# A change to a kernel

A Trainium2 kernel in raw Bass. Each change is traced through the code before it is run; then its result is given, and at the end why.

## The inputs

From the reference program:

~~~python
kernel_name = 'mk_conv_seq_d2_conv_nchw1024_r4_e644af'
~~~

The reference program's inputs, by name, type and shape:

~~~text
x: float32 [4, 256, 16, 16]
L0_conv_w1: float32 [64, 256, 1, 1]
L0_conv_gn1_scale: float32 [64]
L0_conv_gn1_bias: float32 [64]
L0_conv_w_off: float32 [27, 64, 3, 3]
L0_conv_b_off: float32 [27]
L0_conv_w2: float32 [64, 64, 3, 3]
L0_conv_gn2_scale: float32 [64]
L0_conv_gn2_bias: float32 [64]
L0_conv_w3: float32 [256, 64, 1, 1]
L0_conv_gn3_scale: float32 [256]
L0_conv_gn3_bias: float32 [256]
L1_conv_w1: float32 [64, 256, 1, 1]
L1_conv_peg_w: float32 [64, 1, 3, 3]
L1_conv_peg_b: float32 [64]
L1_conv_w2: float32 [64, 64, 3, 3]
L1_conv_w3: float32 [256, 64, 1, 1]
L1_conv_bn1_g: float32 [64]
L1_conv_bn1_b: float32 [64]
L1_conv_bn1_m: float32 [64]
L1_conv_bn1_v: float32 [64]
L1_conv_bn2_g: float32 [64]
L1_conv_bn2_b: float32 [64]
L1_conv_bn2_m: float32 [64]
L1_conv_bn2_v: float32 [64]
L1_conv_bn3_g: float32 [256]
L1_conv_bn3_b: float32 [256]
L1_conv_bn3_m: float32 [256]
L1_conv_bn3_v: float32 [256]
~~~

## The kernel

This version passes the check below.

~~~python
from contextlib import ExitStack
import concourse.bass as bass
from concourse import mybir
P = 128
B, C, H, W = 4, 256, 16, 16
HALVES = 2
B2 = B // HALVES
N = H * W
CB = 64
TAPS = 9
OFF = 3 * TAPS
OFF_ROWS = 32
CH = C // P
PIX = B2 * N
NQ = N // P
T = B2 * NQ
ROWS_Q = H // NQ
PER_SLOT = 3
SLOT_OF = (1, 2, 0)
TURNS = TAPS // PER_SLOT
TAPS_A = 5
BANK = 512
V_MAIN = BANK // CB
UNITS = T * HALVES
ROOT_AT, NORMALISE_AT = 20, 22
WHOLE = UNITS - HALVES
THIRDS = tuple((i, j) for i in range(WHOLE) for j in range(TURNS)) + tuple(
    (WHOLE + h, j) for j in range(TURNS) for h in range(HALVES))
def third_after(t, k):
    return THIRDS.index((HALVES * t + 1, k // PER_SLOT)) + 1
def products_before(i, j):
    return i + 1 if i < WHOLE else WHOLE + HALVES * j + i - WHOLE + 1
HP, WP = H + 2, W + 2
EPS = 1e-5
QMAX = float(2 ** 15 - 1)
LEAST_MAX = 1e-12
ROUND = 1.5 * 2.0 ** 23
QUOTS = 3
SQRT2 = 1.4142135623730951
LEAST_POWER = 2.0 ** -14
F32 = mybir.dt.float32
BF16 = mybir.dt.bfloat16
I32 = mybir.dt.int32
U8 = mybir.dt.uint8
I8 = mybir.dt.int8
ALU = mybir.AluOpType
ACT = mybir.ActivationFunctionType
AX_X = mybir.AxisListType.X
(V_GN1S, V_GN1B, V_GN2S, V_GN2B, V_GN3S, V_GN3B, V_PEGB, V_BOFF, V_BNG, V_BNB, V_BNM, V_BNV) = (
    0, 1, 2, 3, 4, 8, 12, 13, 14, 18, 22, 26)
V_COLS = 30
Q_W1, Q_PEG, Q_W2, Q_W3 = 0, CH * CB, CH * CB + TAPS, CH * CB + TAPS + TAPS * CB
Q_COLS = Q_W3 + C
C_FOLD, C_COORD, C_ID, C_AVG8, C_DEV8 = 0, CB, CB + H, CB + H + P, CB + H + 2 * P
C_COLS = C_DEV8 + P
PIECES = ((0, 0, 0, 1), (0, 0, 1, 1), (1, 0, 0, 2), (0, 1, 0, 2), (1, 1, 0, 2))
IDLE = (7, 2, 3, 4, 8, 5, 1, 7, 7, 5, 0, 6, 0, 6, 0, 2, 0, 3)
def build(nc, x, first, pairs, consts, woff, grid, w2, w3, wq, out):
    with ExitStack() as ctx:
        def sb(name, shape, dt=F32):
            return ctx.enter_context(nc.sbuf_tensor(name, shape, dt))
        def ps(name, shape):
            return ctx.enter_context(nc.psum_tensor(name, shape, F32))
        def sem(name):
            return ctx.enter_context(nc.semaphore(name))
        x_sb = sb("x_sb", [P, CH, B2, HALVES, N])
        first_sb = sb("first_sb", [P, CH * CB + V_COLS])
        w1_sb = first_sb[:, 0:CH * CB].rearrange("p (c o) -> p c o", c=CH)
        vec = first_sb[:, CH * CB:CH * CB + V_COLS]
        consts_sb = sb("consts_sb", [P, C_COLS])
        pairs_sb = sb("pairs_sb", [P, 2 * P])
        avg2, dev2 = pairs_sb[:, 0:P], pairs_sb[:, P:2 * P]
        ident = consts_sb[:, C_ID:C_ID + P]
        avg8 = consts_sb[:, C_AVG8:C_AVG8 + P]
        dev8 = consts_sb[:, C_DEV8:C_DEV8 + P]
        fold = consts_sb[:, C_FOLD:C_FOLD + CB]
        coord = consts_sb[:, C_COORD:C_COORD + H]
        woff_sb = sb("woff_sb", [P, TAPS, CB])
        grid_sb = sb("grid_sb", [CB, PIX])
        w2_sb = sb("w2_sb", [P, TAPS * CB])
        w3_sb = sb("w3_sb", [P, HALVES, C])
        wq_sb = sb("wq_sb", [P, Q_COLS])
        wq_mag = sb("wq_mag", [P, Q_COLS])
        wq_sign = sb("wq_sign", [P, Q_COLS])
        wqb = sb("wqb", [P, Q_COLS], BF16)
        w1q = sb("w1q", [P, CH * CB])
        w3q = sb("w3q", [P, C])
        pegq = sb("pegq", [P, TAPS, CB], BF16)
        feat = sb("feat", [P, B2, HP, WP])
        feat_flat = sb("feat_flat", [P, PIX])
        om_sb = sb("om_sb", [P, PIX])
        omt_sb = sb("omt_sb", [P, B2, NQ, HALVES, OFF_ROWS])
        mask = sb("mask", [P, B2, NQ, HALVES, TAPS])
        hats = sb("hats", [P, T, HALVES, 2, TAPS, H])
        g_rows = [sb(f"g_rows{i}", [P, TAPS, H, W]) for i in range(3)]
        g_cols = [[sb(f"g_cols{t}{h}", [P, TAPS * NQ, P]) for h in range(HALVES)] for t in range(T)]
        v_sb = sb("v_sb", [P, B, NQ, TAPS, CB])
        feat2 = sb("feat2", [P, B2, N])
        spent = [g_cols[0][h][:].rearrange("p k n -> p (k n)") for h in range(HALVES)]
        SIZE = CH * PIX * HALVES
        def pieces(t):
            return t.rearrange("p (c b h n) -> p c b h n", c=CH, b=B2, h=HALVES)
        y0 = pieces(spent[0][:, 0:SIZE])
        act = sb("act", [P, B2, N])
        quot, res = (pieces(g_cols[1][h][:].rearrange("p k n -> p (k n)")[:, 0:SIZE]) for h in range(HALVES))
        pads = [sb(f"pad{i}", [P, B2, HALVES, HP, WP], BF16) for i in range(2)]
        raw = sb("raw", [P, B2, N])
        zeros = sb("zeros", [P, P], BF16)
        zero_sb = sb("zero_sb", [P, 1])
        one_sb = sb("one_sb", [P, 1])
        minus_round = sb("minus_round", [P, 1])
        plus_round = sb("plus_round", [P, 1])
        eps_sb = sb("eps_sb", [P, 1])
        stats = sb("stats", [P, B2, 4, 6])
        mv = sb("mv", [P, B2, 4, 2])
        var = sb("var", [P, B2, 4])
        dev_sb = sb("dev_sb", [P, B2, 4])
        std = sb("std", [P, B2, 4])
        rstd = sb("rstd", [P, B2, 4])
        gn_scale = sb("gn_scale", [P, B2, 4])
        mean_gamma = sb("mean_gamma", [P, B2, 4])
        gn_bias = sb("gn_bias", [P, B2, 4])
        bn_std = sb("bn_std", [P, 4])
        bn_inv = sb("bn_inv", [P, 4])
        bn_off = sb("bn_off", [P, 4])
        piece_max = sb("piece_max", [P, B2, 4])
        mx = sb("mx", [P, 5, B2])
        unused = sb("unused", [P, B2 * P])
        least_scale = sb("least_scale", [P, 1])
        first_max = sb("first_max", [P, 5])
        first_scale = sb("first_scale", [P, 5])
        q_inv = sb("q_inv", [P, 5])
        q_scale = sb("q_scale", [P, 5])
        q_floor = sb("q_floor", [P, 1])
        bn_minus = sb("bn_minus", [P, 2])
        bn_mul = sb("bn_mul", [P, 4])
        slot = [ps(f"slot{i}", [P, 2 * BANK]) for i in range(3)]
        both_acc = ps("acc", [P, B2 * BANK])
        acc = [both_acc[:, BANK * b2:BANK * b2 + BANK] for b2 in range(B2)]
        small = [slot[2][:, BANK * b2:BANK * b2 + BANK] for b2 in range(B2)]
        first_in, pairs_in, consts_in, woff_in, grid_in, w2_in, w3_in, wq_in, stored = (
            sem(n) for n in ("first_in", "pairs_in", "consts_in", "woff_in", "grid_in", "w2_in", "w3_in", "wq_in", "stored"))
        x_in = [[sem(f"x_in{b2}{c}") for c in range(CH)] for b2 in range(B2)]
        zeros_ready = sem("zeros_ready")
        pads_zero = sem("pads_zero")
        bn_var_ready = sem("bn_var_ready")
        bn_std_ready = sem("bn_std_ready")
        conv1_done = sem("conv1_done")
        mv_ready = sem("mv_ready")
        sums_done = sem("sums_done")
        sq_ready = sem("sq_ready")
        sq_done = sem("sq_done")
        mean_done = sem("mean_done")
        var_ready = sem("var_ready")
        std_ready = sem("std_ready")
        gn_ready = sem("gn_ready")
        feat_ready = sem("feat_ready")
        flat_ready = sem("flat_ready")
        om_done = sem("om_done")
        om_ready = sem("om_ready")
        om_rest_ready = sem("om_rest_ready")
        omt_done = sem("omt_done")
        omt_ready = sem("omt_ready")
        mask_ready = sem("mask_ready")
        diff_ready = sem("diff_ready")
        abs_ready = sem("abs_ready")
        hats_made = sem("hats_made")
        relu1_ready = sem("relu1_ready")
        hats_ready = sem("hats_ready")
        v_done = sem("v_done")
        v_ready = sem("v_ready")
        g_ready = sem("g_ready")
        turned = sem("turned")
        g_copied = sem("g_copied")
        sampled = sem("sampled")
        feat2_ready = sem("feat2_ready")
        conv3_done = sem("conv3_done")
        norm3_ready = sem("norm3_ready")
        half_read = sem("half_read")
        sign_ready = sem("sign_ready")
        wq_ready = sem("wq_ready")
        placed = sem("placed")
        max_ready = sem("max_ready")
        max_spread = sem("max_spread")
        relu_ready = sem("relu_ready")
        quot_ready = sem("quot_ready")
        quot_by_act = sem("quot_by_act")
        inv_ready = sem("inv_ready")
        whole_by_act = sem("whole_by_act")
        whole_by_dve = sem("whole_by_dve")
        lo_ready = sem("lo_ready")
        hi_ready = sem("hi_ready")
        qconv_done = sem("qconv_done")
        raw_ready = sem("raw_ready")
        act_ready = sem("act_ready")
        sum_ready = sem("sum_ready")
        half_ready = sem("half_ready")
        res_ready = sem("res_ready")
        chain = sem("dve_chain")
        block = ctx.enter_context(nc.Block())
        def window(tile, b2, k):
            dy, dx = k // 3, k % 3
            return tile[:, b2, dy:dy + H, dx:dx + W]
        def inner(tile, b2):
            return tile[:, b2, 1:1 + H, 1:1 + W]
        def image(t):
            return t.rearrange("p (y x) -> p y x", y=H)
        def conv3_out(c, h, b2):
            if b2 == 1 and c == 0:
                return acc[h][:, 0:N]
            bank = c * (1 - b2)
            return slot[h][:, BANK * bank:BANK * bank + N]
        def vars_of(b2):
            return small[0][:, 16:20] if b2 == 0 else slot[1][:, BANK:BANK + 4]
        def sums_of(n, b2):
            return acc[0][:, N:N + 8] if n == 3 else small[b2][:, 0:8]
        SPREADS = (0, 1, 3, 4, 5)
        def spread_of(n, b2):
            return small[0][:, P + P * b2:2 * P + P * b2]
        def last_out(c, b2):
            return ((slot[0], slot[1]), (both_acc, slot[2]))[b2][c][:].rearrange("p (h n) -> p h n", h=HALVES)[:, :, 0:N]
        def rows(h):
            return slice(CB * h, CB * h + CB)
        def flat(t):
            return t.rearrange("p h n -> p (h n)")
        x_v = x.rearrange("(h b) (c p) n -> b c p h n", h=HALVES, c=CH)
        out_v = out.rearrange("(h b) (c p) n -> b c p h n", h=HALVES, c=CH)
        @block.sync
        def _(sp):
            sp.dma_start(first_sb[:], first).then_inc(first_in, 16)
            sp.dma_start(x_sb[:, 1, 0], x_v[0, 1]).then_inc(x_in[0][1], 16)
            sp.dma_start(pairs_sb[:], pairs).then_inc(pairs_in, 16)
            for c in range(CH):
                sp.dma_start(x_sb[:, c, 1], x_v[1, c]).then_inc(x_in[1][c], 16)
            sp.dma_start(woff_sb[:], woff).then_inc(woff_in, 16)
            sp.dma_start(grid_sb[:], grid).then_inc(grid_in, 16)
            sp.dma_start(consts_sb[:], consts).then_inc(consts_in, 16)
            sp.dma_start(w2_sb[:], w2).then_inc(w2_in, 16)
            sp.dma_start(wq_sb[:], wq).then_inc(wq_in, 16)
            sp.dma_start(w3_sb[:], w3).then_inc(w3_in, 16)
            for i, (c, b2, h, n) in enumerate(PIECES):
                sp.wait_ge(res_ready, i + 1)
                if i == len(PIECES) - 1:
                    sp.wait_ge(half_ready, 1)
                sp.dma_start(out_v[b2, c, :, h:h + n], res[:, c, b2, h:h + n]).then_inc(stored, 16)
            sp.wait_ge(stored, 16 * len(PIECES))
        @block.gpsimd
        def _(pool):
            nc.gpsimd.memset(feat[:], 0.0).then_inc(pads_zero, 1)
            for t in pads:
                nc.gpsimd.memset(t[:], 0.0).then_inc(pads_zero, 1)
            for b2 in range(B2):
                pool.wait_ge(feat_ready, b2 + 1)
                nc.gpsimd.tensor_copy(image(feat_flat[:, N * b2:N * b2 + N]), inner(feat, b2)).then_inc(flat_ready, 1)
            pool.wait_ge(wq_ready, 1)
            nc.gpsimd.tensor_tensor(
                pegq[:], fold.unsqueeze(1).to_broadcast([P, TAPS, CB]),
                wqb[:, Q_PEG:Q_PEG + TAPS].unsqueeze(2).to_broadcast([P, TAPS, CB]), ALU.mult).then_inc(placed, 1)
        @block.tensor
        def _(pe):
            def idle(n, bank):
                for _ in range(n):
                    nc.tensor.matmul(bank.rearrange("p (r n) -> p r n", n=P), zeros[:],
                                     zeros[:].unsqueeze(1).to_broadcast([P, BANK // P, P]), start=True, stop=True)
            spare = slot[1][:, BANK:2 * BANK]
            pe.wait_ge(zeros_ready, 1)
            idle(IDLE[0], spare)
            def conv1(b2):
                for c in range(CH):
                    pe.wait_ge(x_in[b2][c], 16)
                    for h in range(HALVES):
                        mm = nc.tensor.matmul(acc[b2][rows(h), 0:N], w1_sb[:, c, :], x_sb[:, c, b2, h, :],
                                              start=(c == 0), stop=(c == CH - 1))
                mm.then_inc(conv1_done, 1)
            def pair_sums(n, b2):
                pe.wait_ge(mv_ready, n)
                nc.tensor.matmul(sums_of(n, b2)[:, 0:2], avg2, mv[:, b2, 0, :], start=True, stop=True)
                nc.tensor.matmul(sums_of(n, b2)[:, 4:5], dev2, mv[:, b2, 0, 0:1], start=True, stop=True
                                 ).then_inc(sums_done, 1)
            pe.wait_ge(first_in, 16)
            conv1(0)
            idle(IDLE[1], spare)
            pe.wait_ge(pairs_in, 16)
            pair_sums(1, 0)
            conv1(1)
            def om_step(b2, s):
                for p in range(2):
                    k = s + TAPS_A * p
                    if k < TAPS:
                        mm = nc.tensor.matmul(slot[0][CB * p:CB * p + CB, BANK * b2:BANK * b2 + N],
                                              woff_sb[:, k, :], window(feat, b2, k), start=(s == 0),
                                              stop=(k in (TAPS_A - 1, TAPS - 1)))
                return mm
            def om_turn(b2):
                pe.wait_ge(om_ready, b2 + 1)
                pe.wait_ge(om_rest_ready, b2 + 1)
                for q in range(NQ):
                    at = N * b2 + P * q
                    mm = nc.tensor.matmul(slot[1][:, BANK * b2 + CB * q:BANK * b2 + CB * q + CB],
                                          om_sb[:, at:at + P], fold, start=True, stop=True)
                mm.then_inc(omt_done, 1)
            v_banks = [small[0], small[1], acc[0], acc[1]]
            def make_v(i):
                b2, q, h = i // 4, i // 2 % 2, i % 2
                pe.wait_ge(flat_ready, b2 + 1)
                if i >= 4:
                    pe.wait_ge(v_ready, i - 3)
                at = N * b2 + P * q
                lhs = feat_flat[rows(h), at:at + P]
                nc.tensor.matmul(v_banks[i % 4], lhs, w2_sb[rows(h), 0:BANK], start=True, stop=True
                                 ).then_inc(v_done, 1)
            def make_last_v(i):
                b2, q, h = i // 4, i // 2 % 2, i % 2
                at = BANK * h + CB * (i // 2)
                return nc.tensor.matmul(slot[0][:, at:at + CB], feat_flat[rows(h), N * b2 + P * q:N * b2 + P * q + P],
                                        w2_sb[rows(h), BANK:TAPS * CB], start=True, stop=True)
            pe.wait_ge(woff_in, 16)
            pe.wait_ge(feat_ready, 1)
            for s in range(TAPS_A):
                mm = om_step(0, s)
                if s == 1:
                    pair_sums(2, 1)
            mm.then_inc(om_done, 1)
            pe.wait_ge(w2_in, 16)
            make_v(0)
            pe.wait_ge(feat_ready, 2)
            for s in range(TAPS_A):
                mm = om_step(1, s)
                if s == 1:
                    pe.wait_ge(consts_in, 16)
                    om_turn(0)
            mm.then_inc(om_done, 1)
            for i in range(1, 4):
                make_v(i)
            om_turn(1)
            for i in range(4):
                make_last_v(i)
            for i in range(4, 2 * T):
                make_v(i)
                mm = make_last_v(i)
            mm.then_inc(v_done, 1)
            def turn(n):
                i, j = THIRDS[n]
                pe.wait_ge(g_ready, products_before(i, j))
                if n < TURNS:
                    pe.wait_ge(v_ready, (5, 6, 2 * T + 1)[n])
                else:
                    pe.wait_ge(g_copied, n - TURNS + 1)
                for k in range(PER_SLOT * j, PER_SLOT * j + PER_SLOT):
                    for q in range(NQ):
                        at = CB * (NQ * (k - PER_SLOT * j) + q)
                        for r in range(HALVES):
                            mm = nc.tensor.transpose(
                                slot[SLOT_OF[n % TURNS]][:, BANK * r + at:BANK * r + at + CB],
                                g_rows[i % 3][rows(r), k, ROWS_Q * q:ROWS_Q * q + ROWS_Q, :],
                                ident[rows(r), CB * r:CB * r + CB])
                mm.then_inc(turned, 1)
            def sample(t, first_tap, last_tap):
                b2, at = t // NQ, P * (t % NQ)
                for k in range(first_tap, last_tap + 1):
                    pe.wait_ge(g_copied, third_after(t, k))
                    for q in range(NQ):
                        for h in range(HALVES):
                            mm = nc.tensor.matmul(
                                acc[b2][rows(h), at:at + P], v_sb[:, B2 * h + b2, q, k, :],
                                g_cols[t][h][:, NQ * k + q, :],
                                start=(k == 0 and q == 0), stop=(k == TAPS - 1 and q == NQ - 1))
                return mm
            def turns(first, last):
                for n in range(first, last + 1):
                    turn(n)
            turns(0, 5)
            sample(0, 0, 4)
            turns(6, 8)
            sample(0, 5, 6)
            turns(9, 11)
            sample(0, 7, 8)
            sample(1, 0, 3)
            turns(12, 14)
            sample(1, 4, 6)
            turns(15, 17)
            sample(1, 7, 8).then_inc(sampled, 1)
            sample(2, 0, 3)
            turns(18, 20)
            pair_sums(3, 0)
            sample(2, 4, 6)
            turns(21, 23)
            sample(2, 7, 8)
            sample(3, 0, 1)
            def conv3(b2):
                pe.wait_ge(feat2_ready, b2 + 1)
                for c in range(CH):
                    if b2 == 1 and c == 1:
                        pe.wait_ge(norm3_ready, 2)
                    for h in range(HALVES):
                        mm = nc.tensor.matmul(conv3_out(c, h, b2), w3_sb[rows(h), h, P * c:P * c + P],
                                              feat2[rows(h), b2, :], start=True, stop=True)
                    mm.then_inc(conv3_done, 1)
            def eight_means(b2):
                pe.wait_ge(mv_ready, 4 + 2 * b2)
                if b2 == 0:
                    nc.tensor.matmul(small[b2][:, 8:12], avg8, mv[:, b2, :, 0], start=True, stop=True)
                mm = nc.tensor.matmul(small[b2][:, 12:16], dev8, mv[:, b2, :, 0], start=True, stop=True)
                if b2 == 1:
                    mm.then_inc(sums_done, 1)
                mm = nc.tensor.matmul(vars_of(b2), avg8, mv[:, b2, :, 1], start=True, stop=False,
                                      skip_group_check=True)
                if b2 == 0:
                    mm.then_inc(sums_done, 1)
            def eight_vars(b2):
                pe.wait_ge(sq_ready, b2 + 1)
                nc.tensor.matmul(vars_of(b2), avg8, dev_sb[:, b2, :], start=False, stop=True,
                                 skip_group_check=True
                                 ).then_inc(sq_done, 1)
                if b2 == 1:
                    nc.tensor.matmul(small[b2][:, 8:12], avg8, mv[:, b2, :, 0], start=True, stop=True
                                     ).then_inc(mean_done, 1)
            def spread_max(n, b2=0):
                biased = n >= 3
                if biased:
                    pe.wait_ge(raw_ready, B2 * (n - 2))
                else:
                    pe.wait_ge(max_ready, SPREADS[n] - (n == 2 and b2 == 0))
                nc.tensor.matmul(spread_of(n, b2), mx[:, n, (b2, B2 - 1)[biased]:(b2, B2 - 1)[biased] + 1].to_broadcast([P, P]), ident,
                                 start=not biased, stop=True, is_transpose=not biased,
                                 skip_group_check=True).then_inc(max_spread, 1)
            def spread_bias(n):
                pe.wait_ge(quot_ready, QUOTS + B2 * (n - 3) + 1)
                nc.tensor.matmul(spread_of(n, 0), bn_off[:, n - 3:n - 2].to_broadcast([P, P]), ident,
                                 start=True, stop=False, skip_group_check=True)
            pe.wait_ge(w3_in, 16)
            pe.wait_ge(g_copied, len(THIRDS))
            conv3(0)
            sample(3, 2, 8).then_inc(sampled, 1)
            eight_means(0)
            pair_sums(5, 1)
            idle(2, acc[0])
            eight_vars(0)
            idle(6, acc[0])
            conv3(1)
            pe.wait_ge(norm3_ready, 3)
            idle(IDLE[5], slot[0][:, BANK:2 * BANK])
            pe.wait_ge(half_read, 1)
            eight_means(1)
            idle(IDLE[6], slot[0][:, BANK:2 * BANK])
            eight_vars(1)
            idle(IDLE[7] + 4, slot[0][:, BANK:2 * BANK])
            spread_max(1)
            idle(IDLE[8], spare)
            for b2 in range(B2):
                for c in range(CH):
                    if b2 == c:
                        pe.wait_ge(whole_by_dve, b2 + 1)
                    else:
                        pe.wait_ge(whole_by_act, b2 + 1)
                    for h in range(HALVES):
                        mm = nc.tensor.matmul(acc[b2][rows(h), 0:N], w1q[:, CB * c:CB * c + CB],
                                              quot[:, c, b2, h, :], start=(c == 0), stop=(c == CH - 1))
                mm.then_inc(qconv_done, 1)
                if b2 == 1:
                    spread_max(2, 0)
                    idle(1, spare)
                    spread_max(2, 1)
            idle(IDLE[9], spare)
            def parts_ready(n, b2):
                pe.wait_ge(lo_ready, HALVES * (B2 * (n - 2) + b2 + 1))
                pe.wait_ge(hi_ready, HALVES * (B2 * (n - 2) + b2 + 1))
            def window_conv(weights, pad, n):
                spread_bias(n + 1)
                for b2 in range(B2):
                    parts_ready(n, b2)
                    for k in range(TAPS):
                        for h in range(HALVES):
                            mm = nc.tensor.matmul(acc[b2][rows(h), 0:N], weights(k), window(pad[:, b2], h, k),
                                                  start=(k == 0), stop=(k == TAPS - 1))
                    mm.then_inc(qconv_done, 1)
                spread_max(n + 1)
                idle(IDLE[11 + 2 * (n - 2)], spare)
            pe.wait_ge(placed, 1)
            window_conv(lambda k: pegq[:, k, :], pads[0], 2)
            window_conv(lambda k: wqb[:, Q_W2 + CB * k:Q_W2 + CB * k + CB], pads[1], 3)
            for b2 in range(B2):
                if b2 == 0:
                    pe.wait_ge(whole_by_dve, 3)
                else:
                    pe.wait_ge(whole_by_act, 3)
                for c in range(CH):
                    for h in range(HALVES):
                        mm = nc.tensor.matmul(last_out(c, b2)[:, h, :], w3q[rows(h), P * c:P * c + P],
                                              quot[:, 0, 0].rearrange("p b n -> p (b n)")[rows(h), N * b2:N * b2 + N],
                                              start=True, stop=True)
                    mm.then_inc(qconv_done, 1)
        @block.scalar
        def _(a):
            a.dma_start(x_sb[:, 0, 0], x_v[0, 0]).then_inc(x_in[0][0], 16)
            nc.scalar.preload_act_table(ACT.Sqrt)
            a.wait_ge(bn_var_ready, 1)
            nc.scalar.activation(bn_std[:], bn_std[:], ACT.Sqrt).then_inc(bn_std_ready, 1)
            def root(done, b2):
                a.wait_ge(var_ready, done)
                nc.scalar.activation(std[:, b2, 0:1], var[:, b2, 0:1], ACT.Sqrt, bias=eps_sb[:, 0:1]
                                     ).then_inc(std_ready, 1)
            def normalise(done, b2, dst, src, ready):
                a.wait_ge(gn_ready, 2 * done)
                nc.scalar.activation(dst, src, ACT.Relu, bias=gn_bias[:, b2, 0:1], scale=gn_scale[:, b2, 0:1]
                                     ).then_inc(ready, 1)
            root(1, 0)
            a.wait_ge(pads_zero, 1)
            normalise(1, 0, inner(feat, 0), image(acc[0][:, 0:N]), feat_ready)
            root(2, 1)
            normalise(2, 1, inner(feat, 1), image(acc[1][:, 0:N]), feat_ready)
            def copy_om_rest(b2):
                a.wait_ge(om_done, b2 + 1)
                nc.scalar.activation(om_sb[CB:P, N * b2:N * b2 + N], slot[0][CB:P, BANK * b2:BANK * b2 + N],
                                     ACT.Copy).then_inc(om_rest_ready, 1)
            def make_mask(b2):
                a.wait_ge(omt_ready, b2 + 1)
                nc.scalar.activation(mask[:, b2], omt_sb[:, b2, :, :, 2 * TAPS:OFF], ACT.Sigmoid
                                     ).then_inc(mask_ready, 1)
            def copy_omt(b2):
                a.wait_ge(omt_done, b2 + 1)
                nc.scalar.activation(omt_sb[:, b2].rearrange("p q h o -> p (q h o)"),
                                     slot[1][:, BANK * b2:BANK * b2 + NQ * CB], ACT.Copy).then_inc(omt_ready, 1)
                make_mask(b2)
            def distance(t):
                a.wait_ge(diff_ready, t - 1)
                v = hats[:, t].rearrange("p h a k y -> p (h a k y)")
                nc.scalar.activation(v, v, ACT.Abs).then_inc(abs_ready, 1)
                a.wait_ge(abs_ready, t - 1)
                nc.scalar.activation(v, v, ACT.Relu, bias=one_sb[:, 0:1], scale=-1.0).then_inc(relu1_ready, 1)
            v_banks = [small[0], small[1], acc[0], acc[1]]
            def copy_v(i):
                b2, q, h = i // 4, i // 2 % 2, i % 2
                a.wait_ge(v_done, i + 1)
                nc.scalar.activation(v_sb[:, B2 * h + b2, q, 0:V_MAIN, :].rearrange("p k o -> p (k o)"),
                                     v_banks[i % 4], ACT.Copy).then_inc(v_ready, 1)
            copy_om_rest(0)
            nc.scalar.preload_act_table(ACT.Sigmoid)
            make_mask(0)
            copy_om_rest(1)
            for i in range(2 * T):
                copy_v(i)
                if i == 3:
                    copy_omt(1)
            a.wait_ge(v_done, 2 * T + 1)
            for h in range(HALVES):
                last = nc.scalar.activation(v_sb[:, B2 * h:B2 * h + B2, :, V_MAIN, :],
                                            slot[0][:, BANK * h:BANK * h + T * CB].rearrange(
                                                "p (b q o) -> p b q o", b=B2, q=NQ), ACT.Copy)
            last.then_inc(v_ready, 1)
            def copy_g(n):
                i, j = THIRDS[n]
                per = PER_SLOT * NQ
                a.wait_ge(turned, n + 1)
                src = slot[SLOT_OF[n % TURNS]][:].rearrange("p (r n) -> p r n", r=HALVES)[:, :, 0:per * CB]
                dst = g_cols[i // HALVES][i % HALVES][:, per * j:per * j + per, :]
                nc.scalar.activation(dst.rearrange("p k (r n) -> p k r n", r=HALVES),
                                     src.rearrange("p r (k n) -> p k r n", k=per), ACT.Copy).then_inc(g_copied, 1)
            for n in range(len(THIRDS)):
                copy_g(n)
                if n == 8:
                    distance(2)
                if n == 11:
                    distance(3)
                    nc.scalar.preload_act_table(ACT.Sqrt)
                if n == 14:
                    a.wait_ge(wq_in, 16)
                    nc.scalar.activation(wq_sign[:], wq_sb[:], ACT.Sign).then_inc(sign_ready, 1)
                if n == ROOT_AT:
                    root(3, 0)
                if n == NORMALISE_AT:
                    normalise(3, 0, feat2[:, 0, :], acc[0][:, 0:N], feat2_ready)
            def norm3(b2, pieces3=(0, 1, 2)):
                a.wait_ge(gn_ready, 2 * (5 + b2))
                for i in pieces3:
                    c, h = i // HALVES, i % HALVES
                    nc.scalar.activation(y0[:, c, b2, h, :], conv3_out(c, h, b2),
                                         ACT.Identity, bias=gn_bias[:, b2, i:i + 1], scale=gn_scale[:, b2, i:i + 1]
                                         ).then_inc(norm3_ready, 1)
            def relu0(b2):
                a.wait_ge(sum_ready, 4 * b2 + 4)
                nc.scalar.activation(flat(y0[:, 0, b2]), flat(y0[:, 0, b2]), ACT.Relu).then_inc(relu_ready, 1)
            def square4(b2):
                a.wait_ge(sums_done, 4 + 2 * b2)
                nc.scalar.activation(dev_sb[:, b2, :], small[b2][:, 12:16], ACT.Square).then_inc(sq_ready, 1)
            def root4(b2):
                a.wait_ge(sq_done, b2 + 1)
                nc.scalar.activation(std[:, b2, :], vars_of(b2), ACT.Sqrt, bias=eps_sb[:, 0:1]
                                     ).then_inc(std_ready, 1)
            square4(0)
            root(4, 1)
            root4(0)
            normalise(4, 1, feat2[:, 1, :], acc[1][:, 0:N], feat2_ready)
            norm3(0)
            square4(1)
            root4(1)
            relu0(0)
            norm3(1)
            relu0(1)
            def high_part(dst, src, done):
                a.wait_ge(quot_ready, done)
                nc.scalar.activation(dst, src, ACT.Copy, scale=256.0).then_inc(hi_ready, 1)
            def byte(t, n, dt):
                return t.bitcast(dt).rearrange("p (n e) -> p n e", e=4)[:, :, n]
            def whole(t):
                nc.scalar.activation(t, t, ACT.Identity, bias=minus_round[:, 0:1]).then_inc(whole_by_act, 1)
            a.wait_ge(inv_ready, 1)
            by_act = flat(quot[:, 1, 0])
            nc.scalar.activation(by_act, flat(y0[:, 1, 0]), ACT.Identity, bias=plus_round[:, 0:1],
                                 scale=q_inv[:, 1:2]).then_inc(quot_by_act, 1)
            a.wait_ge(quot_by_act, 1)
            whole(by_act)
            a.wait_ge(quot_ready, 2)
            whole(flat(quot[:, 0, 1]))
            q2 = quot[:, 0, 0].rearrange("p b n -> p (b n)")
            def high_parts(n, dst):
                for b2 in range(B2):
                    for h in range(HALVES):
                        src = byte(q2[rows(h), N * b2:N * b2 + N], 1, I8)
                        high_part(dst(b2, h), image(src), QUOTS + B2 * (n - 2) + b2 + 1)
            a.wait_ge(pads_zero, 3)
            for n in (2, 3):
                high_parts(n, lambda b2, h: inner(pads[n - 2][CB:P, b2], h))
                for b2 in range(B2):
                    a.wait_ge(raw_ready, B2 * (n - 2) + b2 + 1)
                    nc.scalar.activation(act[:, b2, :], raw[:, b2, :], ACT.Relu, bias=bn_off[:, n - 2:n - 1]
                                         ).then_inc(act_ready, 1)
            a.wait_ge(quot_ready, QUOTS + 3 * B2)
            nc.scalar.activation(q2[:, N:2 * N], q2[:, N:2 * N], ACT.Identity, bias=minus_round[:, 0:1]
                                 ).then_inc(whole_by_act, 1)
            for i, (c, b2, h, n) in enumerate(PIECES):
                a.wait_ge(sum_ready, 4 * B2 + i + 1)
                if i == len(PIECES) - 1:
                    n = 1
                piece = flat(res[:, c, b2, h:h + n])
                nc.scalar.activation(piece, piece, ACT.Relu, bias=bn_off[:, 2 + c:3 + c]).then_inc(res_ready, 1)
        @block.vector
        def _(dve):
            count = [0]
            def settle(ins):
                count[0] += 1
                ins.then_inc(chain, 1)
                dve.wait_ge(chain, count[0])
            def before_next(ins):
                count[0] += 1
                ins.then_inc(chain, 1)
            tt, ts, stt = nc.vector.tensor_tensor, nc.vector.tensor_scalar, nc.vector.scalar_tensor_tensor
            nc.vector.memset(zeros[:], 0.0).then_inc(zeros_ready, 1)
            nc.vector.memset(eps_sb[:], EPS)
            nc.vector.memset(zero_sb[:], 0.0)
            nc.vector.memset(least_scale[:], LEAST_MAX / QMAX)
            nc.vector.memset(one_sb[:], 1.0)
            nc.vector.memset(minus_round[:], -ROUND)
            nc.vector.memset(plus_round[:], ROUND)
            dve.wait_ge(first_in, 16)
            ts(bn_std[:], vec[:, V_BNV:V_BNV + 4], EPS, None, ALU.add).then_inc(bn_var_ready, 1)
            def moments(b2):
                settle(nc.vector.bn_stats(stats[:, b2, 0, :], acc[b2][:, 0:N]))
                nc.vector.bn_aggr(mv[:, b2, 0, :], stats[:, b2, 0, :]).then_inc(mv_ready, 1)
            def pair_var(done, b2):
                dve.wait_ge(sums_done, done)
                sums = sums_of(done, b2)
                ts(var[:, b2, 0:1], sums[:, 4:5], sums[:, 4:5], sums[:, 1:2], ALU.mult, ALU.add
                   ).then_inc(var_ready, 1)
            def pair_scale(done, b2, gamma, beta):
                before_next(tt(mean_gamma[:, b2, 0:1], sums_of(done, b2)[:, 0:1], vec[:, gamma:gamma + 1], ALU.mult))
                dve.wait_ge(std_ready, min(done, 4))
                settle(nc.vector.reciprocal(rstd[:, b2, 0:1], std[:, b2, 0:1]))
                tt(gn_scale[:, b2, 0:1], rstd[:, b2, 0:1], vec[:, gamma:gamma + 1], ALU.mult).then_inc(gn_ready, 1)
                stt(gn_bias[:, b2, 0:1], mean_gamma[:, b2, 0:1], rstd[:, b2, 0:1], vec[:, beta:beta + 1], ALU.mult,
                    ALU.subtract, reverse1=True).then_inc(gn_ready, 1)
            dve.wait_ge(conv1_done, 1)
            moments(0)
            pair_var(1, 0)
            pair_scale(1, 0, V_GN1S, V_GN1B)
            dve.wait_ge(conv1_done, 2)
            moments(1)
            pair_var(2, 1)
            pair_scale(2, 1, V_GN1S, V_GN1B)
            def add_grid(b2):
                dve.wait_ge(om_done, b2 + 1)
                stt(om_sb[0:CB, N * b2:N * b2 + N], slot[0][0:CB, BANK * b2:BANK * b2 + N],
                    vec[0:CB, V_BOFF:V_BOFF + 1], grid_sb[:, N * b2:N * b2 + N], ALU.add, ALU.add
                    ).then_inc(om_ready, 1)
            def differences(t):
                dve.wait_ge(omt_ready, t // NQ + 1)
                return tt(hats[:, t].rearrange("p h a k y -> p h (a k) y"),
                          omt_sb[:, t // NQ, t % NQ, :, 0:2 * TAPS].unsqueeze(3).to_broadcast(
                              [P, HALVES, 2 * TAPS, H]),
                          coord.unsqueeze(1).unsqueeze(1).to_broadcast([P, HALVES, 2 * TAPS, H]), ALU.subtract)
            def make_hats(t):
                v = hats[:, t].rearrange("p h a k y -> p (h a k y)")
                settle(ts(v.bitcast(I32), v.bitcast(I32), 0x7FFFFFFF, None, ALU.bitwise_and))
                ts(v, v, 1.0, 1.0, ALU.min, ALU.subtract).then_inc(hats_made, 1)
            def apply_mask(t):
                if t < NQ:
                    dve.wait_ge(hats_made, t + 1)
                else:
                    dve.wait_ge(relu1_ready, t - 1)
                dve.wait_ge(mask_ready, t // NQ + 1)
                tt(hats[:, t, :, 1], hats[:, t, :, 1],
                   mask[:, t // NQ, t % NQ].unsqueeze(3).to_broadcast([P, HALVES, TAPS, H]), ALU.mult
                   ).then_inc(hats_ready, 1)
            def make_g(i, first_tap=0, last_tap=TAPS - 1):
                t, h = i // HALVES, i % HALVES
                taps = slice(first_tap, last_tap + 1)
                shape = [P, last_tap + 1 - first_tap, H, W]
                dve.wait_ge(hats_ready, t + 1)
                if i >= 3:
                    dve.wait_ge(turned, TURNS * (i - 2))
                tt(g_rows[i % 3][:, taps], hats[:, t, h, 1, taps].unsqueeze(3).to_broadcast(shape),
                   hats[:, t, h, 0, taps].unsqueeze(2).to_broadcast(shape), ALU.mult).then_inc(g_ready, 1)
            dve.wait_ge(grid_in, 16)
            dve.wait_ge(consts_in, 16)
            add_grid(0)
            dve.wait_ge(bn_std_ready, 1)
            settle(nc.vector.reciprocal(bn_std[:], bn_std[:]))
            settle(tt(bn_inv[:], bn_std[:], vec[:, V_BNG:V_BNG + 4], ALU.mult))
            settle(tt(bn_off[:], bn_inv[:], vec[:, V_BNM:V_BNM + 4], ALU.mult))
            settle(tt(bn_off[:], vec[:, V_BNB:V_BNB + 4], bn_off[:], ALU.subtract))
            settle(stt(bn_off[:, 0:1], bn_inv[:, 0:1], vec[:, V_PEGB:V_PEGB + 1], bn_off[:, 0:1], ALU.mult, ALU.add))
            settle(ts(bn_minus[:], bn_off[:, 0:2], -1.0, None, ALU.mult))
            dve.wait_ge(omt_done, 1)
            nc.vector.tensor_copy(omt_sb[:, 0].rearrange("p q h o -> p (q h o)"), slot[1][:, 0:NQ * CB]
                                  ).then_inc(omt_ready, 1)
            settle(differences(0))
            make_hats(0)
            add_grid(1)
            apply_mask(0)
            make_g(0)
            make_g(1)
            settle(differences(1))
            make_hats(1)
            apply_mask(1)
            make_g(2)
            differences(2).then_inc(diff_ready, 1)
            make_g(3)
            differences(3).then_inc(diff_ready, 1)
            apply_mask(2)
            make_g(4)
            make_g(5)
            apply_mask(3)
            def make_third(j, h):
                make_g(WHOLE + h, PER_SLOT * j, PER_SLOT * j + PER_SLOT - 1)
            make_third(0, 0)
            make_third(0, 1)
            make_third(1, 0)
            make_third(1, 1)
            dve.wait_ge(sampled, 1)
            moments(0)
            make_third(2, 0)
            dve.wait_ge(wq_in, 16)
            settle(ts(wq_mag[:].bitcast(I32), wq_sb[:].bitcast(I32), 0x7FFFFFFF, None, ALU.bitwise_and))
            settle(ts(wq_mag[:], wq_mag[:], SQRT2, 1e-20 * SQRT2, ALU.mult, ALU.add))
            pair_var(3, 0)
            make_third(2, 1)
            pair_scale(3, 0, V_GN2S, V_GN2B)
            settle(ts(wq_mag[:].bitcast(I32), wq_mag[:].bitcast(I32), 0x7F800000, None, ALU.bitwise_and))
            settle(ts(wq_mag[:], wq_mag[:], LEAST_POWER, 1.0, ALU.max, ALU.min))
            dve.wait_ge(sign_ready, 1)
            tt(wqb[:], wq_mag[:], wq_sign[:], ALU.mult).then_inc(wq_ready, 1)
            tt(w1q[:], wq_mag[:, Q_W1:Q_W1 + CH * CB], wq_sign[:, Q_W1:Q_W1 + CH * CB], ALU.mult).then_inc(wq_ready, 1)
            def eight_moments(b2):
                for c in range(CH):
                    dve.wait_ge(conv3_done, CH * b2 + c + 1)
                    for h in range(HALVES):
                        last = nc.vector.bn_stats(stats[:, b2, HALVES * c + h, :],
                                                  conv3_out(c, h, b2))
                    settle(last)
                    for i in range(HALVES * c, HALVES * c + HALVES):
                        last = nc.vector.bn_aggr(mv[:, b2, i, :], stats[:, b2, i, :])
                last.then_inc(mv_ready, 1)
            def eight_scale(b2):
                if b2 == 0:
                    dve.wait_ge(std_ready, 5)
                else:
                    dve.wait_ge(mean_done, 1)
                before_next(tt(mean_gamma[:, b2, :], small[b2][:, 8:12], vec[:, V_GN3S:V_GN3S + CH * HALVES],
                               ALU.mult))
                dve.wait_ge(std_ready, 5 + b2)
                settle(nc.vector.reciprocal(rstd[:, b2, :], std[:, b2, :]))
                tt(gn_scale[:, b2, :], rstd[:, b2, :], vec[:, V_GN3S:V_GN3S + CH * HALVES], ALU.mult
                   ).then_inc(gn_ready, 1)
                settle(tt(dev_sb[:, b2, :], rstd[:, b2, :], mean_gamma[:, b2, :], ALU.mult))
                tt(gn_bias[:, b2, :], vec[:, V_GN3B:V_GN3B + CH * HALVES], dev_sb[:, b2, :], ALU.subtract
                   ).then_inc(gn_ready, 1)
            def norm3(b2):
                dve.wait_ge(gn_ready, 2 * (5 + b2))
                ts(y0[:, 1, b2, 1, :], conv3_out(1, 1, b2), gn_scale[:, b2, 3:4],
                   gn_bias[:, b2, 3:4], ALU.mult, ALU.add).then_inc(half_read, 1)
            def add_residual(b2, order):
                for i, normed in order:
                    c, h = i // HALVES, i % HALVES
                    if normed:
                        dve.wait_ge(norm3_ready, 3 * b2 + normed)
                    else:
                        dve.wait_ge(half_read, b2 + 1)
                    last = nc.vector.tensor_tensor_reduce(y0[:, c, b2, h, :], y0[:, c, b2, h, :], x_sb[:, c, b2, h, :],
                                                          1.0, 0.0, ALU.add, ALU.max, piece_max[:, b2, i:i + 1])
                    last.then_inc(sum_ready, 1)
            def largest(b2):
                dve.wait_ge(sum_ready, 4 * b2 + 4)
                if b2 == B2 - 1:
                    nc.vector.tensor_reduce(mx[:, 1, 0:1], piece_max[:].rearrange("p b i -> p (b i)"), AX_X, ALU.max
                                            ).then_inc(max_ready, 1)
                return ts(flat(y0[:, 1, b2]), flat(y0[:, 1, b2]), 0.0, None, ALU.max)
            def make_scale(n, floor):
                dve.wait_ge(max_spread, SPREADS[n])
                cols = B2 * P if n == 2 else P
                settle(nc.vector.tensor_tensor_reduce(unused[:, 0:cols], small[0][:, P:P + cols],
                                                      zero_sb[:].to_broadcast([P, cols]), 1.0 / QMAX,
                                                      floor, ALU.add, ALU.max,
                                                      q_scale[:, n:n + 1]))
                last = nc.vector.reciprocal(q_inv[:, n:n + 1], q_scale[:, n:n + 1])
                if n == 1:
                    last.then_inc(inv_ready, 1)
                    dve.wait_ge(inv_ready, 1)
                else:
                    settle(last)
            eight_moments(0)
            dve.wait_ge(sampled, 2)
            moments(1)
            pair_var(5, 1)
            pair_scale(5, 1, V_GN2S, V_GN2B)
            eight_scale(0)
            norm3(0)
            eight_moments(1)
            add_residual(0, ((3, 0), (0, 1), (1, 2), (2, 3)))
            largest(0)
            eight_scale(1)
            norm3(1)
            add_residual(1, ((3, 0), (0, 1), (1, 2), (2, 3)))
            last = largest(1)
            settle(last)
            make_scale(1, least_scale[:, 0:1])
            def quotient(n, dst, src):
                ts(dst, src, q_inv[:, n:n + 1], ROUND, ALU.mult, ALU.add).then_inc(quot_ready, 1)
            def byte(t, n, dt):
                return t.bitcast(dt).rearrange("p (n e) -> p n e", e=4)[:, :, n]
            def low_part(dst, src, done):
                dve.wait_ge(quot_ready, done)
                nc.vector.tensor_copy(dst, src).then_inc(lo_ready, 1)
            def whole(t, done):
                dve.wait_ge(quot_ready, done)
                ts(t, t, ROUND, None, ALU.subtract).then_inc(whole_by_dve, 1)
            dve.wait_ge(relu_ready, 1)
            quotient(1, flat(quot[:, 0, 0]), flat(y0[:, 0, 0]))
            whole(flat(quot[:, 0, 0]), 1)
            dve.wait_ge(relu_ready, 2)
            quotient(1, flat(quot[:, 0, 1]), flat(y0[:, 0, 1]))
            quotient(1, flat(quot[:, 1, 1]), flat(y0[:, 1, 1]))
            whole(flat(quot[:, 1, 1]), 3)
            q2 = quot[:, 0, 0].rearrange("p b n -> p (b n)")
            def parts(n, srcs, dst):
                if n > 2:
                    done = HALVES * B2 * (n - 2)
                    dve.wait_ge(hi_ready, done)
                    dve.wait_ge(lo_ready, done)
                def quotients(b2):
                    if n > 2:
                        dve.wait_ge(act_ready, B2 * (n - 3) + b2 + 1)
                    quotient(n, q2[:, N * b2:N * b2 + N], srcs[b2])
                def low_parts(b2):
                    for h in range(HALVES):
                        low = byte(q2[rows(h), N * b2:N * b2 + N], 0, U8)
                        low_part(dst(b2, h), image(low), QUOTS + B2 * (n - 2) + b2 + 1)
                quotients(0)
                if n == 4:
                    dve.wait_ge(quot_ready, QUOTS + 2 * B2 + 1)
                    ts(q2[:, 0:N], q2[:, 0:N], ROUND, None, ALU.subtract).then_inc(whole_by_dve, 1)
                    quotients(1)
                    before_next(ts(bn_mul[:, 2:4], bn_inv[:, 2:4], q_scale[:, 4:5], None, ALU.mult))
                else:
                    low_parts(0)
                    quotients(1)
                    low_parts(1)
            for b2 in range(B2):
                dve.wait_ge(qconv_done, b2 + 1)
                nc.vector.tensor_reduce(mx[:, 2, b2:b2 + 1], acc[b2][:, 0:N], AX_X, ALU.max,
                                        apply_absolute_value=True).then_inc(max_ready, 1)
                if b2 == 0:
                    settle(ts(q_floor[:], q_inv[:, 1:2], LEAST_MAX / QMAX, None, ALU.mult))
            make_scale(2, q_floor[:, 0:1])
            parts(2, [acc[b2][:, 0:N] for b2 in range(B2)], lambda b2, h: inner(pads[0][0:CB, b2], h))
            settle(tt(q_scale[:, 2:3], q_scale[:, 2:3], q_scale[:, 1:2], ALU.mult))
            settle(tt(bn_mul[:, 0:1], q_scale[:, 2:3], bn_inv[:, 0:1], ALU.mult))
            for n in (3, 4):
                for b2 in range(B2):
                    dve.wait_ge(qconv_done, B2 * (n - 2) + b2 + 1)
                    if n == 4:
                        dve.wait_ge(act_ready, b2 + 1)
                    top = mx[:, n, b2:b2 + 1]
                    least = mx[:, n, b2 - 1:b2] if b2 > 0 else bn_minus[:, n - 3:n - 2]
                    if b2 > 0:
                        dve.wait_ge(raw_ready, B2 * (n - 3) + b2)
                    nc.vector.tensor_tensor_reduce(raw[:, b2, :], acc[b2][:, 0:N],
                                                   bn_mul[:, n - 3:n - 2].to_broadcast([P, N]), 1.0,
                                                   least, ALU.mult, ALU.max, top
                                                   ).then_inc(raw_ready, 1)
                make_scale(n, least_scale[:, 0:1])
                parts(n, [act[:, b2, :] for b2 in range(B2)],
                      (lambda b2, h: inner(pads[1][0:CB, b2], h)))
                if n == 3:
                    settle(tt(bn_mul[:, 1:2], q_scale[:, 3:4], bn_inv[:, 1:2], ALU.mult))
                    tt(w3q[:], wq_mag[:, Q_W3:Q_W3 + C], wq_sign[:, Q_W3:Q_W3 + C], ALU.mult).then_inc(wq_ready, 1)
            dve.wait_ge(chain, count[0])
            for i, (c, b2, h, n) in enumerate(PIECES):
                dve.wait_ge(qconv_done, 3 * B2 + CH * b2 + c + 1)
                stt(res[:, c, b2, h:h + n], last_out(c, b2)[:, h:h + n], bn_mul[:, 2 + c:3 + c],
                    y0[:, c, b2, h:h + n], ALU.mult, ALU.add).then_inc(sum_ready, 1)
            dve.wait_ge(sum_ready, 4 * B2 + len(PIECES))
            ts(res[:, c, b2, 1, :], res[:, c, b2, 1, :], bn_off[:, 2 + c:3 + c], 0.0, ALU.add, ALU.max
               ).then_inc(half_ready, 1)
def kernel(**inputs):
    import numpy as np
    import concourse.bacc as bacc
    from concourse.bass_utils import run_bass_kernel_spmd as run
    f = np.float32
    a = {k: np.asarray(v) for k, v in inputs.items()}
    first = np.zeros((P, CH * CB + V_COLS), f)
    first[:, 0:CH * CB] = a["L0_conv_w1"][:, :, 0, 0].reshape(CB, CH, P).transpose(2, 1, 0).reshape(P, CH * CB)
    vec = first[:, CH * CB:]
    def both(col, v):
        vec[:CB, col] = v
        vec[CB:, col] = v
    for col, name in ((V_GN1S, "L0_conv_gn1_scale"), (V_GN1B, "L0_conv_gn1_bias"), (V_GN2S, "L0_conv_gn2_scale"),
                      (V_GN2B, "L0_conv_gn2_bias"), (V_PEGB, "L1_conv_peg_b")):
        both(col, a[name])
    for col, name in ((V_GN3S, "L0_conv_gn3_scale"), (V_GN3B, "L0_conv_gn3_bias")):
        vec[:, col:col + CH * HALVES] = np.repeat(a[name].reshape(CH, P).T, HALVES, axis=1)
    for h in range(HALVES):
        vec[OFF_ROWS * h:OFF_ROWS * h + OFF, V_BOFF] = a["L0_conv_b_off"]
    for col, p in ((V_BNG, "g"), (V_BNB, "b"), (V_BNM, "m"), (V_BNV, "v")):
        both(col, a["L1_conv_bn1_" + p])
        both(col + 1, a["L1_conv_bn2_" + p])
        vec[:, col + 2:col + 4] = a["L1_conv_bn3_" + p].reshape(CH, P).T
    consts = np.zeros((P, C_COLS), f)
    eye = np.eye(P, dtype=f)
    consts[:, C_ID:C_ID + P] = eye
    pairs = np.zeros((P, 2 * P), f)
    for g, t, at_avg, at_dev in ((2, pairs, 0, P), (8, consts, C_AVG8, C_DEV8)):
        mean = np.kron(np.eye(P // g, dtype=f), np.full((g, g), 1.0 / g, f))
        t[:, at_avg:at_avg + P] = mean
        t[:, at_dev:at_dev + P] = eye - mean
    for p in range(2):
        consts[CB * p:CB * p + CB, C_FOLD:C_FOLD + CB] = eye[0:CB, 0:CB]
    consts[:, C_COORD:C_COORD + H] = np.arange(H, dtype=f)
    woff = np.zeros((HALVES, CB, TAPS, HALVES, OFF_ROWS), f)
    for h in range(HALVES):
        woff[h, :, :, h, 0:OFF] = a["L0_conv_w_off"].reshape(OFF, CB, TAPS).transpose(1, 2, 0)
    grid = np.zeros((HALVES, OFF_ROWS, B2, H, W), f)
    for k in range(TAPS):
        grid[:, k] = np.arange(W, dtype=f) + (k % 3 - 1)
        grid[:, TAPS + k] = (np.arange(H, dtype=f) + (k // 3 - 1))[:, None]
    w2 = np.zeros((HALVES, CB, TAPS * CB), f)
    w2[:] = a["L0_conv_w2"].reshape(CB, CB, TAPS).transpose(1, 2, 0).reshape(CB, TAPS * CB)
    w3 = np.zeros((HALVES, CB, HALVES, C), f)
    for h in range(HALVES):
        w3[h, :, h] = a["L0_conv_w3"][:, :, 0, 0].T
    wq = np.zeros((HALVES, CB, Q_COLS), f)
    wq.reshape(P, Q_COLS)[:, Q_W1:Q_W1 + CH * CB] = a["L1_conv_w1"][:, :, 0, 0].reshape(CB, CH, P).transpose(
        2, 1, 0).reshape(P, CH * CB)
    wq[:, :, Q_PEG:Q_PEG + TAPS] = a["L1_conv_peg_w"].reshape(CB, TAPS)
    wq[:, :, Q_W2:Q_W2 + TAPS * CB] = a["L1_conv_w2"].reshape(CB, CB, TAPS).transpose(1, 2, 0).reshape(CB, TAPS * CB)
    wq[:, :, Q_W3:Q_W3 + C] = a["L1_conv_w3"][:, :, 0, 0].T
    arrays = {
        "x": np.ascontiguousarray(a["x"]).reshape(B, C, N), "first": first, "pairs": pairs, "consts": consts,
        "woff": woff.reshape(P, TAPS, CB), "grid": grid.reshape(CB, PIX), "w2": w2.reshape(P, TAPS * CB),
        "w3": w3.reshape(P, HALVES, C), "wq": wq.reshape(P, Q_COLS),
    }
    nc = bacc.Bacc("TRN2", target_bir_lowering=False, num_devices=1)
    args = [nc.dram_tensor(k, v.shape, F32, kind="ExternalInput").ap() for k, v in arrays.items()]
    out = nc.dram_tensor("out", (B, C, N), F32, kind="ExternalOutput").ap()
    build(nc, *args, out)
    r = run(nc, [arrays], core_ids=[0])
    return r.results[0]["out"].reshape(B, C, H, W)
~~~

## The check

Each version is built for the chip and then run in the instruction-level simulator with its race detector on. The run must end, and the outputs must be finite and agree with the reference within bounds. A version can fail by a data race, a semaphore race, a deadlock, NaN or inf, wrong values, a read of memory that it has not written, or a refusal by the build. The simulator fills memory that was never written with NaN and refuses most reads of bytes that still belong to an earlier tile. The race detector takes semaphore waits and drains, with what follows from them, as order. Queue order serves between TensorE's matmuls and transposes, except in the row-tile case below; on another engine it does not order a compute instruction's write after an earlier compute instruction's read, whatever the distance. It also counts as data races, when nothing orders them, two engines on one PSUM bank and 32-partition quadrant, reads included; two matmuls from different row tiles of one tiling mode into one bank and quadrant; and two Pool instructions in which different Q7 cores both read or both write the same 16 partitions, the cores being counted from each operand's start partition. A wait on an engine's compute instruction covers its earlier compute instructions. Most reads of SBUF or PSUM bytes last written under another tensor's name are refused, padding included.

## Change 1, to the kernel above

~~~diff
--- before.py
+++ after.py
@@ -322,7 +322,8 @@
                     pair_sums(2, 1)
             mm.then_inc(om_done, 1)
             pe.wait_ge(w2_in, 16)
-            make_v(0)
+            for i in (0, 1):
+                make_v(i)
             pe.wait_ge(feat_ready, 2)
             for s in range(TAPS_A):
                 mm = om_step(1, s)
@@ -330,7 +331,7 @@
                     pe.wait_ge(consts_in, 16)
                     om_turn(0)
             mm.then_inc(om_done, 1)
-            for i in range(1, 4):
+            for i in (2, 3):
                 make_v(i)
             om_turn(1)
             for i in range(4):
~~~

### Trace

1. The diff, hunk by hunk.
 - Hunk 1: after `pe.wait_ge(w2_in, 16)`, `make_v(0)` becomes `for i in (0, 1): make_v(i)`. It touches `feat_flat`, `w2_sb`, `v_banks[0]` = `small[0]` (slot[2], first bank), `v_banks[1]` = `small[1]` (slot[2], second bank), and semaphores `flat_ready` and `v_done`.
 - Hunk 2: `range(1, 4)` becomes `(2, 3)`, touching `acc[0]` and `acc[1]`. So `make_v(1)` now stands before `pe.wait_ge(feat_ready, 2)`, before `om_step(1, s)` and before `om_turn(0)`.

2. Counts. The v products are issued in the order 0, 1, 2, 3, then 4 to 7, as before. `v_done` still rises to 8, then 9 with the last increment. `copy_v(i)` waits `v_done >= i + 1`, so value 2 still means that product 1 is done. No semaphore count moves.

3. Deadlock? `make_v(1)` has i < 4, so it waits only `flat_ready >= 1`. Pool raises that after `feat_ready >= 1`, which ACT raises in `normalise(1, 0, ...)`. `make_v(0)` already needs the same value. Nothing new is waited on, so no cycle closes here.

4. Operands of `make_v(1)`: b2 = 0, q = 0, h = 1. It reads `feat_flat[64:128, 0:128]`, written by Pool's first copy, covered by `flat_ready >= 1`. It also reads `w2_sb[64:128, 0:512]`, covered by `w2_in`. Output is 512 fp32, exactly one bank. Reads are closed.

5. Row tiles. `make_v(0)` uses rows 0-63 into `small[0]`, and `make_v(1)` uses rows 64-127 into `small[1]`. The banks differ, so these two do not meet. The following `om_step(1, ...)` writes slot[0], second bank. This closes too.

6. Who else holds `small[0]` at this point? `pair_sums(1, 0)` wrote `small[0][:, 0:8]`. DVE read it in `pair_var(1, 0)` and `pair_scale(1, 0, ...)`, whose `gn_ready` reaches 2 before ACT's first `feat_ready`. PE has `pe.wait_ge(feat_ready, 1)`, so `make_v(0)` stays ordered.

7. Who else holds `small[1]`? `sums_of(2, 1)` returns `small[1][:, 0:8]`. PE writes it in `pair_sums(2, 1)`, called inside the first om loop at s == 1, with `sums_done` reaching 2. DVE then reads columns 4 and 1 in `pair_var(2, 1)`: `ts(var[...], sums[:, 4:5], sums[:, 4:5], sums[:, 1:2], ...)`. It reads column 0 in `pair_scale(2, 1, ...)`: `before_next(tt(mean_gamma[:, b2, 0:1], sums_of(done, b2)[:, 0:1], ...))`. Does anything order `make_v(1)` after those reads?

8. PE's waits between `pair_sums(2, 1)` and the new `make_v(1)` are `w2_in` and `flat_ready >= 1`. The first is a DMA that sp issues with no wait. The second follows `feat_ready` 1, hence `gn_ready` 2, which DVE raised before `moments(1)` and before either read. PE's earlier `mv_ready >= 2` also precedes the reads on DVE. None covers them.

9. In the earlier order, `pe.wait_ge(feat_ready, 2)` stood in front. That value comes from `normalise(2, 1, ...)`, which waits `gn_ready >= 4`, raised after DVE's second `pair_scale`, so both reads were finished. The move takes `make_v(1)` out from behind that wait.

10. Consequence: PE writes `small[1][:, 0:512]` on all partitions while DVE may still read columns 0, 1 and 4. That is an unordered write after read on the same words. It is also a PE write beside a DVE read in one bank and quadrant, which the Trainium skill's PSUM page says the chip does not arbitrate and reports as a collision. A late DVE read would take v values as the group statistics.

11. Remaining place: `make_v(2)` and `make_v(3)` write `acc[0]` and `acc[1]` after `feat_ready >= 2`, so ACT's normalise reads of both banks are done. Closed.

12. Weighing: counts, progress, operand reads and row tiles hold. The one fault is `make_v(1)` into `small[1]` against DVE's reads of `sums_of(2, 1)`. The order is missing on every schedule, whereas wrong values depend on timing. The forecast is a data race reported on that bank.

Verdict before the run: it fails with a data race (chance of passing: 3 in 100).

### Result

The version failed with a data race.

~~~text
PsumBankConflict: PSUM bank conflict (core 0): DVE READ(slot2) and the earlier PE WRITE(slot2) both use PSUM bank 5, partitions 0-31, and nothing orders them: the earlier instruction is PE instruction #32 and engine DVE is only synchronized with PE instructions through #25.
Prior Instruction I-133 :  PE Matmult wait:S[flat_ready]>=1 out=[dt.float32@slot2_set+512:[[1024, 128], [1, 512]]] in=[dt.float32@w2_sb_set+36864:[[576, 64], [1, 512]], dt.float32@feat_flat_set+32768:[[512, 64], [1, 128]]] start_tensor_calc=True stop_tensor_calc=True tile_size=(64, 128) tile_position=(64, 0)  update:S[v_done]++1
Current Instruction I-1096 : DVE TensorScalarPtr wait:S[sums_done]>=2 out=[dt.float32@var_set+4:[[8, 128], [1, 1]]] in=[dt.float32@slot2_set+516:[[1024, 128], [1, 1]], dt.float32@slot2_set+516:[[1024, 128], [1, 1]], dt.float32@slot2_set+513:[[1024, 128], [1, 1]]] op0=AluOpType.mult reverse0=False op1=AluOpType.add reverse1=False apply_transpose=False is_tensor_scalar_addr=False is_scalar_tensor_tensor=False is_tensor_tensor_scan=False negate_second_output=False  update:S[var_ready]++1
~~~

## Trying a fix

Steps 7 to 9 found this: PE #32 is `make_v(1)` writing `small[1]` (bank 5), and I-1096 is the read in `pair_var(2, 1)`. DVE is synchronized only through PE #25. The product needs `feat_ready >= 2`, which covers both `pair_var` and `pair_scale` reads.

~~~diff
--- before.py
+++ after.py
@@ -323,7 +323,7 @@
             mm.then_inc(om_done, 1)
             pe.wait_ge(w2_in, 16)
-            for i in (0, 1):
-                make_v(i)
+            make_v(0)
             pe.wait_ge(feat_ready, 2)
+            make_v(1)
             for s in range(TAPS_A):
                 mm = om_step(1, s)
~~~

`feat_ready` 2 follows `gn_ready` 4, which DVE raises after its last read of `small[1]`, so the write is ordered. Product 1 still precedes the second offset loop and `om_turn(0)`. PE already waited for this value before that loop, so no cycle is added, and `v_done` keeps its order and counts. The remaining risk is a row-tile conflict, but the neighbouring products write other banks. A pass is expected. Chance of passing: 96 in 100.

The patched version passed the check.

The pass confirms that ordering `make_v(1)` after `feat_ready` 2 removes the reported conflict; the patched version was not run on a chip. The patch cures the fault. It gives up issuing product 1 ahead of that wait, but keeps it ahead of the second offset loop and `om_turn(0)`. A wait for `gn_ready >= 4` before `make_v(1)` would be another place, free of ACT's second normalise; no run tested it.

## Why change 1 failed

The rule that decides the case is the checker's: two engines on one bank and 32-partition quadrant need an order. The PSUM page of the Trainium skill states it for the chip as well. Before the change, `pe.wait_ge(feat_ready, 2)` stood in front of product 1 and supplied that order.

On a chip nothing holds PE back: the page gives collision errors and bad reads, and an overwritten sum would give wrong statistics. How often it would strike is not run.

The trace in hindsight. Steps 7 to 9 decided it, and they hold. The message names only the `pair_var` read; the column 0 read in `pair_scale` lies behind it in the same gap. The closures of `small[0]` in step 6 and of `acc[0]`, `acc[1]` in step 11 agree with the code. The patched version passes with `make_v(0)` still ahead of the wait, and with `make_v(2)` and `make_v(3)` where change 1 left them.

To carry over. When a matmul is moved ahead of a wait, list the last reads and writes by other engines in the banks and quadrants of its output, small statistics columns included, and check that waits still in front of it can be met only after those accesses.
